# A change to a kernel

A Trainium2 kernel in Tile. Each change is traced through the code before it is run; then its result is given, and at the end why.

## The inputs

From the reference program:

~~~python
kernel_name = 'mk_adj_resnorm_d2_adj_512_b29884'
def setup_inputs(seed: int = 0):
    np.random.seed(seed)
    _w = jnp.asarray
    def _rec_inputs():
        import jax
        import jax.numpy as jnp
        _gk = jax.random.key(seed)
        x = -0.0005207 + 1.001 * jax.random.normal(jax.random.fold_in(_gk, 1), (4096, 512), jnp.float32)
        _a = jax.random.bernoulli(jax.random.fold_in(_gk, 2), 0.0078125, (4096, 4096))
        _af = _a.astype(jnp.float32)
        adj = _af
        return x, adj
    x, adj = _rec_inputs()
    def _L0_gnn_setup():
        import jax, jax.numpy as jnp
        import numpy as np
        N = 4096
        IN = 512
        D = 128
        H = 4
        SLOPE = 0.2
        NEG = -1e+30
        key = jax.random.key(seed)
        ks = jax.random.split(key, 8)
        stdv = 1.0 / np.sqrt(H * D)
        inputs = jax.random.normal(ks[0], (N, IN), jnp.float32)
        adjacency = jax.random.randint(ks[1], (N, N), 0, 2).astype(jnp.float32)
        weight = jax.random.uniform(ks[2], (IN, H * D), jnp.float32, -stdv, stdv)
        weight_u = jax.random.uniform(ks[3], (H, D, 1), jnp.float32, -1.0, 1.0)
        weight_v = jax.random.uniform(ks[4], (H, D, 1), jnp.float32, -1.0, 1.0)
        bias = jax.random.uniform(ks[5], (1, H * D), jnp.float32, -stdv, stdv)
        proj_w = jax.random.normal(ks[6], (IN, H * D), jnp.float32) * 0.02
        proj_b = jnp.zeros((H * D,), jnp.float32)
        return {'inputs': inputs, 'adjacency': adjacency, 'weight': weight, 'weight_u': weight_u, 'weight_v': weight_v, 'bias': bias, 'proj_w': proj_w, 'proj_b': proj_b}
    _L0_gnn_all = _L0_gnn_setup()
    _L0_gnn_in = {k: v for k, v in _L0_gnn_all.items() if k in ('weight', 'weight_u', 'weight_v', 'bias', 'proj_w', 'proj_b', )}
    del _L0_gnn_all
    def _L1_gnn_setup():
        import jax, jax.numpy as jnp
        import numpy as np
        N = 4096
        INPUT_DIM = 512
        KEY_DIM = 64
        OUT_DIM = 512
        N_HEADS = 8
        IDENTITY_BIAS = 0.01
        MASK_VAL = 1e+16
        def _xavier(key, shape, gain=np.sqrt(2.0)):
            std = gain * np.sqrt(2.0 / (shape[-2] + shape[-1]))
            return jax.random.normal(key, shape, dtype=jnp.float32) * np.float32(std)
        key = jax.random.key(seed)
        kx, ka, kk, kq, kv, ko = jax.random.split(key, 6)
        node_matrix = jax.random.normal(kx, (N, INPUT_DIM), dtype=jnp.float32)
        adjacency_matrix = jax.random.bernoulli(ka, 0.01, (N, N)).astype(jnp.float32)
        Wks = _xavier(kk, (N_HEADS, INPUT_DIM, KEY_DIM))
        Wqs = _xavier(kq, (N_HEADS, INPUT_DIM, KEY_DIM))
        Wvs = _xavier(kv, (N_HEADS, INPUT_DIM, KEY_DIM))
        Wo = _xavier(ko, (N_HEADS, KEY_DIM, OUT_DIM))
        return {'node_matrix': node_matrix, 'adjacency_matrix': adjacency_matrix, 'Wks': Wks, 'Wqs': Wqs, 'Wvs': Wvs, 'Wo': Wo}
    _L1_gnn_all = _L1_gnn_setup()
    _L1_gnn_in = {k: v for k, v in _L1_gnn_all.items() if k in ('Wks', 'Wqs', 'Wvs', 'Wo', )}
    del _L1_gnn_all
    return {
        "x": x,
        "adj": adj,
        "L0_gnn_weight": _L0_gnn_in["weight"],
        "L0_gnn_weight_u": _L0_gnn_in["weight_u"],
        "L0_gnn_weight_v": _L0_gnn_in["weight_v"],
        "L0_gnn_bias": _L0_gnn_in["bias"],
        "L0_gnn_proj_w": _L0_gnn_in["proj_w"],
        "L0_gnn_proj_b": _L0_gnn_in["proj_b"],
        "L1_gnn_Wks": _L1_gnn_in["Wks"],
        "L1_gnn_Wqs": _L1_gnn_in["Wqs"],
        "L1_gnn_Wvs": _L1_gnn_in["Wvs"],
        "L1_gnn_Wo": _L1_gnn_in["Wo"],
    }
~~~

## The kernel

This version passes the check below. Parts that the changes do not touch are left out, as marked.

~~~python
from contextlib import ExitStack
import concourse.bass as bass
import concourse.tile as tile
from concourse import mybir
from concourse.masks import make_identity
from concourse._compat import with_exitstack
F32 = mybir.dt.float32
BF16 = mybir.dt.bfloat16
I32 = mybir.dt.int32
F8 = mybir.dt.float8e4
AF = mybir.ActivationFunctionType
ALU = mybir.AluOpType
AX = mybir.AxisListType
DRAM = bass.MemoryType.DRAM
PSUM = bass.MemoryType.PSUM
P = 128
# ... lines 17 to 22 left out
F_MAX = 40.0
SUM_MIN = 1e-20
SUM_MAX = 1e30
class Later:
# ... lines 27 to 29 left out
    def at(self, steps, fn):
        self.todo.append((self.n + steps, fn))
    def step(self):
        self.n += 1
        due = [fn for n, fn in self.todo if n <= self.n]
        self.todo = [(n, fn) for n, fn in self.todo if n > self.n]
        for fn in due:
            fn()
# ... lines 38 to 57 left out
):
    nc = tc.nc
    N, D = x.shape
    H0, D0, _ = weight_u.shape
    H1, _, KD = wks.shape
    NT = N // P
    NG = NT // 4
    KC = D // P
    PW = 1024
    NP = N // PW
    BT = PW // P
    LA = 6
    HP = P // KD
    const = ctx.enter_context(tc.tile_pool(name="gconst", bufs=1))
    small = ctx.enter_context(tc.tile_pool(name="gsmall", bufs=3))
    dram = ctx.enter_context(tc.tile_pool(name="gdram", bufs=1, space=DRAM))
# ... lines 74 to 78 left out
    x1_d = [dram.tile([P, D], F32, name=f"x1_d{i}") for i in range(NT)]
# ... lines 80 to 103 left out
    def attention(heads, width, values, front, finish, ring, work, psum, copy_engine):
        pending = []
        state = {}
        def drain():
            if pending:
                pending.pop(0)()
        def products(i, h, c, k, pt):
            def go():
                o = state[i]["o"]
                for b in range(4):
                    j = c * BT + k * 4 + b
                    nc.tensor.matmul(o[:, h * width:(h + 1) * width], pt[:, b, :],
                                     values[:, j, h * width:(h + 1) * width],
                                     start=(j == 0), stop=(j == NT - 1))
                if h == heads - 1 and j == NT - 1:
                    s = state.pop(i)
                    finish(i, s["o"], s["nm"], s["sums"])
            return go
        def back(i, h, c):
            s = state[i]
            if h == 0 and c == 0:
                s["o"] = psum.tile([P, heads * width], F32, name="o_ps", bufs=1)
            z = s.pop((h, c))
            nc.scalar.activation(z, z, AF.Exp, bias=s["nm"][:, h:h + 1], scale=1.0,
                                 accum_out=s["sums"][:, h, c:c + 1])
            for k in range(BT // 4):
# ... lines 130 to 133 left out
                pt = work.tile([P, 4, P], F32, name="pt", bufs=3)
                if copy_engine(k) == "scalar":
                    nc.scalar.activation(pt, p, AF.Copy)
                else:
                    nc.vector.tensor_copy(pt, p)
                drain()
                pending.append(products(i, h, c, k, pt))
        steps = [(i, h, c) for i in range(NT) for h in range(heads) for c in range(NP)]
        for n in range(len(steps) + LA):
            if n < len(steps):
                i, h, c = steps[n]
                if h == 0 and c == 0:
                    state[i] = {
                        "nm": small.tile([P, heads], F32, name="nm"),
                        "sums": small.tile([P, heads, NP], F32, name="sums"),
                    }
                if c == 0:
                    mx = small.tile([P, NP], F32, name="mx")
# ... lines 152 to 154 left out
                if c == NP - 1:
                    nc.vector.tensor_reduce(state[i]["nm"][:, h:h + 1], mx, AX.X, ALU.max,
# ... lines 157 to 161 left out
    def one_over_sums(sums, heads):
        total = small.tile([P, heads], F32, name="total")
        nc.vector.tensor_reduce(total, sums, AX.X, ALU.add)
        rinv = small.tile([P, heads], F32, name="rinv")
        nc.vector.reciprocal(rinv, total)
        return rinv
    with tc.tile_pool(name="l0", bufs=1) as l0:
        support = l0.tile([P, NT, D], F32, name="support")
        f1_b = l0.tile([P, H0, N], F32, name="f1_b")
        f2 = l0.tile([P, NT, H0], F32, name="f2")
        with tc.tile_pool(name="l0s", bufs=2) as sp, \
                tc.tile_pool(name="l0sp", bufs=2, space=PSUM) as ps:
# ... lines 174 to 189 left out
            for g in range(NG):
                if g + 1 < NG:
                    load_x(g + 1)
                xg = xs.pop(g)
                xT = sp.tile([P, KC, 4 * P], F32, name="xT")
                transpose_group(xT, xg, ps, "t_ps")
                f1 = sp.tile([P, 4, H0], F32, name="f1")
                for t in range(4):
                    i = 4 * g + t
                    s_ps = ps.tile([P, D], F32, name="s_ps")
                    for c in range(KC):
                        nc.tensor.matmul(s_ps, xT[:, c, t * P:(t + 1) * P], w_sb[:, c, :],
                                         start=(c == 0), stop=(c == KC - 1))
                    b_ps = ps.tile([P, D], F32, name="b_ps")
# ... lines 204 to 206 left out
                    nc.scalar.activation(support[:, i, :], s_ps, AF.Copy)
                    for k, f in ((0, f1[:, t, :]), (1, f2[:, i, :])):
# ... lines 209 to 211 left out
                        nc.vector.tensor_reduce(f, prod, AX.X, ALU.add)
# ... lines 213 to 216 left out
                for h in range(H0):
                    p = ps.tile([P, 4, P], F32, name="f_ps")
# ... lines 219 to 221 left out
                    nc.scalar.activation(f1_b[:, h, g * 4 * P:(g + 1) * 4 * P],
                                         p.rearrange("p t r -> p (t r)"), AF.Copy)
        with tc.tile_pool(name="l0w", bufs=2) as wp, \
                tc.tile_pool(name="l0r", bufs=LA + 2) as ring, \
                tc.tile_pool(name="l0p", bufs=1, space=PSUM) as ps:
            adjs = {}
            bases = {}
            def load_adj(i, c):
                adjs[i, c] = wp.tile([P, PW], F32, name="adj_sb", bufs=NP + 1)
                nc.sync.dma_start(adjs[i, c], adj[i * P:(i + 1) * P, c * PW:(c + 1) * PW])
            def front0(i, h, c, z, m):
                if i == 0 and h == 0:
                    load_adj(0, c)
                if h == 1 and c == 0:
                    bases[i] = wp.tile([P, D], F32, name="y0")
# ... lines 237 to 242 left out
                pen = wp.tile([P, PW], F32, name="pen")
                nc.vector.tensor_scalar(pen, z, 0.0, NEG, op0=ALU.is_equal, op1=ALU.mult)
                nc.vector.tensor_tensor_reduce(z, z, pen, 1.0, LOWEST, ALU.add, ALU.max, m)
                if h == H0 - 1:
                    del adjs[i, c]
                    if i + 1 < NT:
                        load_adj(i + 1, c)
            def finish0(i, o, nm, sums):
# ... lines 251 to 253 left out
                agg = wp.tile([P, H0, D0], F32, name="agg", bufs=1)
                nc.vector.tensor_mul(agg, o.rearrange("p (h d) -> p h d", h=H0),
                                     rinv[:, :, None].to_broadcast([P, H0, D0]))
                y = bases.pop(i)
                nc.vector.tensor_add(y, y, agg.rearrange("p h d -> p (h d)"))
                layernorm(y, y)
                nc.sync.dma_start(x1_d[i], y)
            attention(H0, D0, support, front0, finish0, ring, wp, ps, lambda k: "scalar")
    with tc.tile_pool(name="l1", bufs=1) as l1:
        kT = l1.tile([P, KC, N], F32, name="kT")
        v = l1.tile([P, NT, D], F32, name="v")
        wo_sb = l1.tile([P, KC, D], F32, name="wo_sb")
        nc.scalar.dma_start(wo_sb, wo.rearrange("(c a) k e -> (a k) c e", a=HP))
        with tc.tile_pool(name="l1s", bufs=2) as sp, \
                tc.tile_pool(name="l1sp", bufs=2, space=PSUM) as ps:
            w3 = {}
            for name, src in (("wk", wks), ("wv", wvs), ("wq", wqs)):
                w3[name] = sp.tile([P, KC, H1, KD], F32, name=name, bufs=1)
# ... lines 272 to 276 left out
            def load_x1(g):
                x1s[g] = sp.tile([P, 4, D], F32, name="x1_sb")
                for t in range(4):
                    nc.sync.dma_start(x1s[g][:, t, :], x1_d[4 * g + t])
            load_x1(0)
            for g in range(NG):
                if g + 1 < NG:
                    load_x1(g + 1)
                xT = sp.tile([P, KC, 4 * P], F32, name="x1T", bufs=1)
                transpose_group(xT, x1s.pop(g), ps, "t_ps")
                qg = sp.tile([P, KC, 4 * P], F32, name="q_sb", bufs=1)
                for m in range(KC):
                    k_ps = ps.tile([P, 4 * P], F32, name="k_ps")
# ... lines 290 to 293 left out
                    q_ps = ps.tile([P, 4 * P], F32, name="q_ps")
# ... lines 295 to 297 left out
                    nc.scalar.activation(qg[:, m, :], q_ps, AF.Copy, scale=float(KD) ** -0.5)
                nc.sync.dma_start(q_d[g], qg.rearrange("p c (t r) -> p c t r", r=P))
                for t in range(4):
                    v_ps = ps.tile([P, D], F32, name="v_ps")
# ... lines 302 to 304 left out
                    nc.scalar.activation(v[:, 4 * g + t, :], v_ps, AF.Copy)
        with tc.tile_pool(name="l1w", bufs=2) as wp, \
                tc.tile_pool(name="l1r", bufs=LA + 2) as ring, \
                tc.tile_pool(name="l1p", bufs=1, space=PSUM) as ps:
            pens = {}
            qs = {}
            x1t = {}
            def load_q(i):
                qs[i] = wp.tile([P, KC, P], F32, name="qT")
                nc.sync.dma_start(qs[i], q_d[i // 4][:, :, i % 4, :])
            def load_pen(i, c):
                a = wp.tile([P, PW], F32, name="pen_sb", bufs=NP + 1)
# ... lines 317 to 321 left out
                nc.gpsimd.tensor_scalar(a, a, -1.0, MASK_VAL, op0=ALU.add, op1=ALU.mult)
                if diag:
                    nc.vector.scalar_tensor_tensor(a[:, d:d + P], ident, IDENTITY_BIAS,
                                                   a[:, d:d + P], op0=ALU.mult, op1=ALU.add)
                pens[i, c] = a
            def front1(i, h, c, z, m):
# ... lines 328 to 331 left out
                if h == 1 and c == 0:
                    x1t[i] = wp.tile([P, D], F32, name="y1")
                    nc.sync.dma_start(x1t[i], x1_d[i])
                    if i + 1 < NT:
                        load_q(i + 1)
                a = (h % HP) * KD
                s_ps = ps.tile([P, PW], F32, name="s_ps", bufs=2)
                for b in range(PW // 512):
                    j = c * PW + b * 512
                    nc.tensor.matmul(s_ps[:, b * 512:(b + 1) * 512], qs[i][a:a + KD, h // HP, :],
                                     kT[a:a + KD, h // HP, j:j + 512], start=True, stop=True)
                nc.vector.tensor_tensor_reduce(z, s_ps, pens[i, c], 1.0, LOWEST, ALU.add, ALU.max,
                                               m)
                if h == H1 - 1:
                    del pens[i, c]
                    if i + 1 < NT:
                        load_pen(i + 1, c)
            def finish1(i, o, nm, sums):
                rinv = one_over_sums(sums, H1)
                o_sb = wp.tile([P, H1, KD], F32, name="o_sb", bufs=1)
                nc.vector.tensor_mul(o_sb, o.rearrange("p (h d) -> p h d", h=H1),
                                     rinv[:, :, None].to_broadcast([P, H1, KD]))
                flat = o_sb.rearrange("p h d -> p (h d)")
                t_ps = ps.tile([P, KC, P], F32, name="m_ps")
                for c in range(KC):
                    nc.tensor.transpose(t_ps[:, c, :], flat[:, c * P:(c + 1) * P], ident)
                oT = wp.tile([P, KC, P], F32, name="oT", bufs=1)
                nc.vector.tensor_copy(oT, t_ps)
                y_ps = ps.tile([P, D], F32, name="m_ps")
                for c in range(KC):
                    nc.tensor.matmul(y_ps, oT[:, c, :], wo_sb[:, c, :],
                                     start=(c == 0), stop=(c == KC - 1))
                y = x1t.pop(i)
                nc.vector.tensor_add(y, y, y_ps)
                layernorm(y, y)
                nc.sync.dma_start(out[i * P:(i + 1) * P, :], y)
            attention(H1, KD, v, front1, finish1, ring, wp, ps,
# ... lines 369 to 386 left out
):
    nc = tc.nc
    N, D = x.shape
    H0, D0, _ = weight_u.shape
    H1, _, KD = wks.shape
    NT = N // P
    G = 512
    NG = N // G
    GT = G // P
    KC = D // P
    HP = P // KD
    NP1 = H1 // HP
    CH = 8
    NCH = NT // CH
# ... lines 401 to 405 left out
    NCJ = NT // CJ
    BK = 3
    MS = 64
    MA = 32
    ctx.enter_context(tc.manual_schedule())
    main = ctx.enter_context(ExitStack())
    const = main.enter_context(tc.tile_pool(name="const", bufs=1))
    small = main.enter_context(tc.tile_pool(name="small", bufs=6))
    dram = main.enter_context(tc.tile_pool(name="dram", bufs=1, space=DRAM))
    ident = const.tile([P, P], F32, name="ident")
    make_identity(nc, ident)
    minus_half = const.tile([P, 1], F32, name="minus_half")
    nc.gpsimd.memset(minus_half, -0.5)
    ones = const.tile([P, KD], F32, name="ones")
    nc.gpsimd.memset(ones, 1.0)
    ident_e = const.tile([P, P], F32, name="ident_e")
    nc.vector.tensor_scalar(ident_e, ident, 1.0100501670841679, None, op0=ALU.mult)
    most = const.tile([P, NG * NP1], F32, name="most")
    total = const.tile([P, NG * NP1], F32, name="total")
    base_d = [dram.tile([P, D], F32, name=f"base_d{i}") for i in range(NT)]
    x1_d = [dram.tile([P, D], F32, name=f"x1_d{i}") for i in range(NT)]
    sup_d = [dram.tile([P, NT, W0], F32, name=f"sup_d{h}") for h in range(H0)]
    fr_d = [dram.tile([2, H0, W], F32, name=f"fr_d{w}") for w in range(NW)]
    adj_d = [[dram.tile([W, CJ * P], BF16, name=f"adj_d{w}_{c}") for c in range(NCJ)]
             for w in range(NW)]
    x1T_d = [dram.tile([P, KC, G], F32, name=f"x1T_d{g}") for g in range(NG)]
    k_d = [[dram.tile([P, 2, G], F32, name=f"k_d{m}_{c}") for c in range(NCH)]
           for m in range(NP1)]
    v_d = [[dram.tile([P, CH, P], F32, name=f"v_d{m}_{c}") for c in range(NCH)]
           for m in range(NP1)]
    q_d = [[dram.tile([P, G], F32, name=f"q_d{m}_{g}") for g in range(NG)]
           for m in range(NP1)]
    def on_all_partitions(src, n):
        return bass.AP(tensor=src.tensor, offset=src.offset, ap=[[0, P], [1, n]])
    def normal_factors(y):
        st = small.tile([P, 6], F32, name="bn_st")
        nc.vector.bn_stats(st, y)
        mv = small.tile([P, 2], F32, name="bn_mv")
        nc.vector.bn_aggr(mv, st)
        ve = small.tile([P, 1], F32, name="bn_ve")
        nc.gpsimd.tensor_scalar(ve, mv[:, 1:2], EPS, None, op0=ALU.add)
        rs = small.tile([P, 1], F32, name="bn_rs")
        nc.gpsimd.tensor_tensor(rs, ve, minus_half, op=ALU.pow)
        nb = small.tile([P, 1], F32, name="bn_nb")
# ... lines 450 to 458 stand in the diff
    with tc.tile_pool(name="l0", bufs=NG) as l0, \
            tc.tile_pool(name="l0t", bufs=NCJ) as adjT_p, \
            tc.tile_pool(name="l0w", bufs=2) as wp, \
            tc.tile_pool(name="op", bufs=6, space=PSUM) as op:
        LA = 3
        fs, dj, sup, stage, adjT = {}, {}, {}, {}, {}
        fr_t, agg_t, az_t, o_t, p_t = {}, {}, {}, {}, {}
        pools = [(adjT_p, wp), None]
        passes = [(w, h) for w in range(NW) for h in range(H0)]
        steps = [(w, h, j) for w, h in passes for j in range(NT)]
        def narrow(w, c):
            if w:
                token = small.tile([P, 1], F32, name="token")
                nc.vector.memset(token, 0.0)
                seen = small.tile([P, 1], F32, name="seen")
                nc.gpsimd.tensor_copy(seen, token)
            nc.gpsimd.dma_start(adj_d[w][c],
                                adj[w * W:(w + 1) * W, c * CJ * P:(c + 1) * CJ * P])
        def turn_in0(w, c):
            stage[w, c] = adjT_p.tile([P, CJ, W], BF16, name="stage", bufs=2)
            nc.sync.dma_start_transpose(stage[w, c], adj_d[w][c])
        def shrink(w, c, k):
            if k == 0:
                adjT[w, c] = pools[w % 2][0].tile([P, CJ, W], F8, name="adjT", bufs=NCJ)
            nc.scalar.activation(adjT[w, c][:, k, :], stage[w, c][:, k, :], AF.Copy,
                                 saturate=False)
        def values(n, g):
            sup[n, g] = pools[n % 2][1].tile([P, GT, W0], F32, name="sup_t", bufs=NG)
            return sup[n, g]
        def load_fr(w, h):
            fr_t[w, h] = wp.tile([P, 2, W], F32, name="fr_t")
# ... lines 490 to 494 left out
        def front(w, h, j):
            fr = fr_t[w, h]
            if j % 2 == 0:
                z = wp.tile([P, 2, W], F8, name="z")
# ... lines 499 to 502 left out
                az = wp.tile([P, 2, W], F8, name="az")
                nc.vector.tensor_tensor(
                    az.bitcast(I32), adjT[w, j // CJ][:, j % CJ:j % CJ + 2, :].bitcast(I32),
                    z.bitcast(I32), op=ALU.bitwise_and)
                az_t[w, h, j // 2] = az
            p = wp.tile([P, W], F32, name="p", bufs=LA + 1)
# ... lines 509 to 512 left out
        with tc.tile_pool(name="l0s", bufs=2) as sp:
# ... lines 514 to 533 left out
            def factors(g, s4):
# ... lines 535 to 541 left out
                nc.scalar.activation(fr[:, 0], src, AF.Copy)
                nc.scalar.activation(fr[:, 1], src, AF.Exp, scale=1.0 - SLOPE)
                flat = fs[g].rearrange("p k t h -> p k (t h)")
                nc.vector.tensor_reduce(span[:, g, 0:2], flat, AX.X, ALU.max)
                nc.vector.tensor_reduce(span[:, g, 2:4], flat, AX.X, ALU.min)
# ... lines 547 to 555 left out
                def rest():
                    p = op.tile([P, G], F32, name="o_ps")[0:2 * H0 * GT, 0:P]
# ... lines 558 to 560 left out
                    r0 = g * G % W
                    nc.sync.dma_start(
                        fr_d[g * G // W][:, :, r0:r0 + G].rearrange(
                            "k h (t r) -> (k h) t r", r=P), row)
                later.at(3, rest)
            beside = {}
            for c in range(NCJ):
                beside.setdefault(3 * c + 1, []).append(lambda c=c: narrow(0, c))
                beside.setdefault(3 * c + 6, []).append(lambda c=c: turn_in0(0, c))
                beside.setdefault(3 * c + 8, []).append(lambda c=c: [shrink(0, c, k) for k in (0, 1)])
                beside.setdefault(3 * c + 9, []).append(lambda c=c: [shrink(0, c, k) for k in (2, 3)])
            beside.setdefault(NT // 2, []).append(lambda: load_fr(0, 0))
            beside.setdefault(NT - 2, []).append(lambda: [front(*u) for u in steps[0:LA]])
            xTs = {}
            def turn_x(g, c):
                if c == 0:
                    xTs[g] = sp.tile([P, KC, G], F32, name="xT")
# ... lines 578 to 583 left out
                else:
                    nc.scalar.activation(dst, p.rearrange("p t r -> p (t r)"), AF.Copy)
            for c in range(KC):
                turn_x(0, c)
            for g in range(NG):
                xg = [xs[g * GT + t] for t in range(GT)]
                xT = xTs.pop(g)
                if g == 0:
                    nc.gpsimd.tensor_add(bb[:, 0, :], bb[:, 0, :], bb[:, 1, :])
                for t in range(GT):
                    nc.gpsimd.tensor_tensor(xg[t], xg[t], bb[:, 0, :], op=ALU.add)
                fs[g] = l0.tile([P, 2, GT, H0], F32, name="f")
                s4 = sp.tile([P, GT, H0, W0], F32, name="s4")
                for t in range(GT):
                    i = g * GT + t
                    if t == 1 and g + 2 < NG:
# ... lines 600 to 602 left out
                    s_ps = op.tile([P, G], F32, name="o_ps")
                    for c in range(KC):
                        nc.tensor.matmul(s_ps, xT[:, c, t * P:(t + 1) * P], w_sb[c],
                                         start=(c == 0), stop=(c == KC - 1))
                    if g + 1 < NG and t == GT - 1:
                        turn_x(g + 1, t)
                    b_ps = op.tile([P, G], F32, name="o_ps")
# ... lines 610 to 612 left out
                    if g + 1 < NG and t < GT - 1:
                        turn_x(g + 1, t)
                    nc.scalar.activation(s4[:, t, :, 0:D0],
                                         s_ps.rearrange("p (h d) -> p h d", h=H0), AF.Copy)
                    for k in range(2):
# ... lines 618 to 621 left out
                        nc.vector.tensor_reduce(fs[g][:, k, t, :], prod, AX.X, ALU.add)
                    base = sp.tile([P, D], F32, name="base", bufs=4)
                    nc.vector.tensor_tensor(base, b_ps, xg[t], op=ALU.add)
                    nc.sync.dma_start(base_d[i], base)
                    later.step()
                factors(g, s4)
            later.flush()
        turn_p = right.enter_context(wait_by_tile("turn", 2, side="right"))
        wk = turn_p.tile([P, KC, H1, KD], F32, name="wk", bufs=1)
# ... lines 631 to 633 left out
        def load_xT(g):
            xTs[g] = turn_p.tile([P, KC, G], F32, name="xT1")
            nc.sync.dma_start(xTs[g], x1T_d[g])
        with wait_by_tile("l0v", 2) as vp:
            pools[1] = vp, vp
            def beside_unit(w, h, j):
                n = w * H0 + h
                if j == 2 * LA and n + 1 < len(passes):
                    w1, h1 = passes[n + 1]
                    load_fr(w1, h1)
                    for g in range(NG):
                        nc.sync.dma_start(values(n + 1, g), sup_d[h1][:, g * GT:(g + 1) * GT, :])
                u = h * NT + j
# ... lines 647 to 655 left out
                elif u % 4 == 0 and NT <= u < NT + 4 * KC:
                    load_w(wk, wks, (u - NT) // 4)
                elif h == H0 - 1 and j in (NT // 2, NT // 2 + CJ):
                    load_xT((j - NT // 2) // CJ)
            def finish(w, h, o):
# ... lines 661 to 663 left out
                def invert(k):
                    width = min(BK, WT - k * BK)
                    den = small.tile([P, BK], F32, name="den")
                    nc.vector.tensor_scalar(den[:, 0:width], o[k][:, 0:width, D0], 1e-30, None,
                                            op0=ALU.max)
                    rinv[k] = small.tile([P, BK], F32, name="rinv")
                    nc.vector.reciprocal(rinv[k][:, 0:width], den[:, 0:width])
                def divide(t):
                    k, b = t // BK, t % BK
                    nc.scalar.activation(agg_t[w][:, t, h, :], o[k][:, b, 0:D0], AF.Copy,
                                         scale=rinv[k][:, b:b + 1])
                for k in range(len(o)):
                    later.at(2, lambda k=k: invert(k))
                for t in range(WT):
                    later.at(4 + t, lambda t=t: divide(t))
                    if h == H0 - 1:
                        later.at(5 + t, lambda t=t: add_base(w, t))
                        later.at(12 + 3 * t // 2, lambda t=t: close(w, t))
            def add_base(w, t):
                nc.gpsimd.dma_start(agg_t[w][:, t].rearrange("p h d -> p (h d)"),
                                    base_d[w * WT + t], accum_op=ALU.add)
            def close(w, t):
# ... lines 686 to 688 left out
                def normalise():
                    nc.scalar.activation(y, y, AF.Identity, bias=nb, scale=rs)
                    nc.sync.dma_start(x1_d[i], y)
                later.at(6, normalise)
                later.at(8 if w + 1 < NW else 11, lambda: turn(y, i))
            def turn(y, i):
# ... lines 695 to 697 left out
                later.at(2, lambda: turned(p, i))
            def turned(p, i):
                x1T = turn_p.tile([P, KC, P], F32, name="x1T", bufs=4)
                nc.scalar.activation(x1T, p, AF.Copy)
                nc.sync.dma_start(x1T_d[i // GT][:, :, i % GT * P:(i % GT + 1) * P], x1T)
            for n, (w, h, j) in enumerate(steps):
                if n + LA < len(steps):
                    beside_unit(*steps[n + LA])
                    front(*steps[n + LA])
                if j == 0:
                    o_t[w, h] = [op.tile([P, G], F32, name="o_ps")[:, 0:BK * W0].rearrange(
                        "p (b d) -> p b d", b=BK) for _ in range((WT + BK - 1) // BK)]
                o = o_t[w, h]
                p = p_t.pop((w, h, j))
                s = sup[w * H0 + h, j // GT][:, j % GT, :]
                for t in range(WT):
                    nc.tensor.matmul(o[t // BK][:, t % BK, :], p[:, t * P:(t + 1) * P], s,
                                     start=(j == 0 and t % BK == 0), stop=(j == NT - 1),
                                     skip_group_check=True)
                if j == NT - 1:
                    finish(w, h, o_t.pop((w, h)))
                later.step()
            for _ in range(4 + WT):
                later.step()
    with wait_by_tile("l1", 1) as l1, wait_by_tile("l1a", 2) as lp, \
# ... lines 723 to 729 stand in the diff
        def load_adjT(g, c):
            at[g, c] = lp.tile([P, CH, G], BF16, name="adjT1", bufs=NCH + 2)
            for n in range(0, CH, CJ):
                turn_in(at[g, c][:, n:n + CJ, :], g, c * CH + n)
# ... lines 734 to 740 stand in the diff
                d = mdt[g][:, t, t * P:(t + 1) * P]
                nc.vector.tensor_tensor(d, d, ident_e, op=ALU.max)
        def load_kv(g, m, c):
            kt[g, m, c] = lp.tile([P, 2 * G], F32, name="k_sb", bufs=3)
            nc.sync.dma_start(kt[g, m, c], k_d[m][c].rearrange("p a r -> p (a r)"))
            vt[g, m, c] = lp.tile([P, CH, P], F32, name="v_sb", bufs=3)
            nc.sync.dma_start(vt[g, m, c], v_d[m][c])
        def load_q(g, m):
            qt[g, m] = lp.tile([P, G], F32, name="q_sb")
            nc.sync.dma_start(qt[g, m], q_d[m][g])
        def score(g, m, j):
            s = ps.tile([P, HP, G], F32, name="s_ps")
            a = j % CH * P
            k = kt[g, m, j // CH]
            for c in range(0, P, MS):
                for e in range(HP):
                    r = slice(e * KD, (e + 1) * KD)
                    nc.tensor.matmul(s[c:c + MS, e, :], k[r, a + c:a + c + MS],
                                     qt[g, m][r, :], start=True, stop=True)
            return s
        first = {}
        with wait_by_tile("l1s", 2) as sp:
            wq = sp.tile([P, KC, H1, KD], F32, name="wq", bufs=1)
            wv = sp.tile([P, KC, H1, KD], F32, name="wv", bufs=1)
# ... lines 765 to 768 left out
            def keys_or_queries(g, w, dst):
                for m in range(0, NP1, 2):
                    s = ps.tile([P, HP, G], F32, name="s_ps")
# ... lines 772 to 775 left out
                    kq = sp.tile([P, HP, G], F32, name="kq")
                    if w is wk:
                        nc.vector.tensor_copy(kq, s)
                    else:
                        nc.scalar.activation(kq, s, AF.Copy, scale=float(KD) ** -0.5)
                    for n in range(2):
                        nc.sync.dma_start(dst[m + n][g // 2][:, g % 2, :] if w is wk
                                          else dst[m + n][g], kq[:, n, :])
                    later.step()
                    later.step()
            def all_values(g):
                vg = sp.tile([P, GT, D], F32, name="vg")
                for t in range(0, GT, 2):
                    at_end = g == NG - 1 and t == GT - 2
                    if at_end:
                        for n in range(3):
                            first[n] = score(0, 0, n)
                            nc.scalar.activation(first[n], first[n], AF.Exp)
                        v2 = [xp.tile([P, GT, P], F32, name="x_ps").rearrange("p t r -> p (t r)")
                              for _ in range(2)]
                    else:
                        v2 = ps.tile([P, HP, G], F32, name="s_ps")
# ... lines 798 to 802 left out
                    nc.scalar.activation(vg[:, t, :], v2[0], AF.Copy)
                    if at_end:
                        nc.scalar.activation(vg[:, t + 1, :], v2[1], AF.Copy)
                    else:
                        nc.vector.tensor_copy(vg[:, t + 1, :], v2[1])
                    later.step()
                    later.step()
                for m in range(NP1):
# ... lines 811 to 814 left out
            for g in range(NG):
                if g and g + 1 < NG:
                    load_xT(g + 1)
                if g == NG - 3:
# ... lines 819 to 822 left out
                if g == NG - 2:
                    for c in range(1, NCH):
                        load_adjT(0, c)
                if g == NG - 1:
                    finish_md(0)
                if g > 1:
                    keys_or_queries(g, wk, k_d)
                keys_or_queries(g, wq, q_d)
                all_values(g)
                xTs.pop(g)
            later.flush()
        right.close()
        with wait_by_tile("l1w", 2) as wp, wait_by_tile("l1o", 1, space=PSUM) as op:
            NB = 3
            later = Later()
            pairs = [(g, m) for g in range(NG) for m in range(NP1)]
            units = [(g, m, j) for g, m in pairs for j in range(NT)]
            index = {u: n for n, u in enumerate(units)}
            def loads(u):
                n = index[u]
                g, m, j = u
                if j % CH == 0:
                    if n + CH < len(units):
                        g1, m1, j1 = units[n + CH]
                        if j1 == 0:
                            load_q(g1, m1)
# ... lines 849 to 923 stand in the diff
                def rest():
                    nc.scalar.activation(den, r, AF.Copy, accum_out=most[:, n:n + 1])
                    nc.gpsimd.tensor_tensor(on_t[g][:, m, :], o_sb.pop((g, m)), r, op=ALU.mult)
                for t in range(GT):
                    later.at(1 + t, lambda t=t: invert(t))
# ... lines 929 to 951 stand in the diff
                    nc.scalar.activation(y, y, AF.Identity, bias=nb, scale=rs)
                    nc.sync.dma_start(out[i * P:(i + 1) * P, :], y)
                later.at(wait, normalise)
            per_pair = [list(range(j, min(j + NB, NT))) for j in range(0, NT, NB)]
            n_short = 6
# ... lines 957 to 969 stand in the diff
                    weigh(*u, su)
                if extra_tile:
                    close1(*extra_tile, extra[:, 1, :], wait)
                if extra_sum:
                    divide(*extra_sum, extra[:, 0, :])
                for u in batch:
                    add_up(*u)
                for g, m, j in last:
                    products(g, m, j)
# ... lines 979 to 985 stand in the diff
                for js in per_pair if n + 1 < len(pairs) else last_pair:
                    whole = len(js) == NB
# ... lines 988 to 1031 stand in the diff
                       wvs, wo, out)
_INS = ['x', 'adj', 'L0_gnn_weight', 'L0_gnn_weight_u', 'L0_gnn_weight_v', 'L0_gnn_bias',
        'L0_gnn_proj_w', 'L0_gnn_proj_b', 'L1_gnn_Wks', 'L1_gnn_Wqs', 'L1_gnn_Wvs', 'L1_gnn_Wo']
_OUTS = [((4096, 512), 'float32')]
def kernel(**inputs):
    import numpy as _np
    import concourse.bacc as _bacc
    import concourse.tile as _tile
    from concourse import mybir as _mybir
    from concourse.bass_utils import run_bass_kernel_spmd as _run
    nc = _bacc.Bacc("TRN2", target_bir_lowering=False, num_devices=1)
    arrays, args = {}, []
    for name in _INS:
        a = _np.ascontiguousarray(inputs[name])
        arrays[f"in_{name}_dram"] = a
        args.append(nc.dram_tensor(f"in_{name}_dram", a.shape, _mybir.dt.from_np(a.dtype), kind="ExternalInput").ap())
    for i, (shape, dtype) in enumerate(_OUTS):
        dt = _mybir.dt.from_np(_np.dtype(dtype))
        args.append(nc.dram_tensor(f"out_{i}_dram", shape, dt, kind="ExternalOutput").ap())
    with _tile.TileContext(nc) as tc:
        tile_gat_then_masked_attention(tc, *args)
    r = _run(nc, [arrays], core_ids=[0])
    got = tuple(r.results[0][f"out_{i}_dram"] for i in range(len(_OUTS)))
    return got[0]
~~~

## The check

Each version is built for the chip and then run in the instruction-level simulator with its race detector on. The run must end, and the outputs must be finite and agree with the reference within bounds. A version can fail by a data race, a semaphore race, a deadlock, NaN or inf, wrong values, a read of memory that it has not written, or a refusal by the build. The simulator fills memory that was never written with NaN and refuses most reads of bytes that still belong to an earlier tile. Tile gives a tile its slot at its first write; tiles of one tag take their slots in the order in which the code first writes them, while other ready work may be reordered; a deadlock over slots is found when the kernel is built. The race detector takes semaphore waits and drains, with what follows from them, as order. Queue order serves between TensorE's matmuls and transposes, except in the row-tile case below; on another engine it does not order a compute instruction's write after an earlier compute instruction's read, whatever the distance. It also counts as data races, when nothing orders them, two engines on one PSUM bank and 32-partition quadrant, reads included; two matmuls from different row tiles of one tiling mode into one bank and quadrant; and two Pool instructions in which different Q7 cores both read or both write the same 16 partitions, the cores being counted from each operand's start partition. A wait on an engine's compute instruction covers its earlier compute instructions. Most reads of SBUF or PSUM bytes last written under another tensor's name are refused, padding included.

## Change 1, to the kernel above

~~~diff
--- before.py
+++ after.py
@@ -450,9 +450,27 @@
         nc.gpsimd.tensor_tensor(nb, mv[:, 0:1], rs, op=ALU.mult)
         nc.gpsimd.tensor_scalar(nb, nb, -1.0, None, op0=ALU.mult)
         return rs, nb
+    def count_ok(count):
+        ok = small.tile([P, 8], F32, name="ok")
+        ends = small.tile([P, 6], F32, name="ends")
+        for n, op in ((0, ALU.max), (2, ALU.min)):
+            nc.vector.tensor_reduce(ends[:, 2 + n:4 + n],
+                                    span[:, :, n:n + 2].rearrange("p g k -> p k g"), AX.X, op)
+        nc.vector.tensor_reduce(ends[:, 0:1], total, AX.X, ALU.add)
+        nc.vector.tensor_reduce(ends[:, 1:2], most, AX.X, ALU.add)
+        for n, (value, limit, op) in enumerate((
+                (ends[:, 2:3], F_MAX, ALU.is_le), (ends[:, 3:4], F_MAX, ALU.is_le),
+                (ends[:, 4:5], -F_MAX, ALU.is_ge), (ends[:, 5:6], -F_MAX, ALU.is_ge),
+                (ends[:, 0:1], SUM_MAX, ALU.is_le), (ends[:, 1:2], 1.0 / SUM_MIN, ALU.is_le))):
+            nc.vector.tensor_scalar(ok[:, n:n + 1], value, limit, None, op0=op)
+        all_ok = small.tile([P, 1], F32, name="all_ok")
+        nc.vector.tensor_reduce(all_ok, ok[:, 0:6], AX.X, ALU.min)
+        nc.tensor.matmul(count, all_ok, ones[:, 0:1], start=True, stop=True)
+        nc.vector.tensor_copy(counted, count)
     def wait_by_tile(name, bufs, **kw):
         return tc.tile_pool(name=name, bufs=bufs, reuse_waits="tile", **kw)
     span = const.tile([P, NG, 4], F32, name="span")
+    counted = const.tile([1, 1], I32, name="counted")
     right = main.enter_context(ExitStack())
     xp = right.enter_context(tc.tile_pool(name="xp", bufs=2, space=PSUM, side="right"))
     later = Later()
@@ -723,7 +741,7 @@
             wait_by_tile("l1p", 3, space=PSUM) as ps:
         wo_sb = l1.tile([P, KC, D], F32, name="wo_sb")
         nc.scalar.dma_start(wo_sb, wo.rearrange("(c a) k e -> (a k) c e", a=HP))
-        kt, vt, qt, at, mdt, pt, q_sum, o_t, o_sb, a_sum, on_t = ({} for _ in range(11))
+        kt, vt, qt, at, mdt, pt, pw, q_sum, o_t, o_sb, on_t = ({} for _ in range(11))
         def turn_in(dst, g, j0):
             r = g * G % W
             nc.sync.dma_start_transpose(dst, adj_d[g * G // W][j0 // CJ][r:r + G, :])
@@ -734,7 +752,7 @@
         def load_md(g):
             mdb = lp.tile([P, GT, G], BF16, name="mdb", bufs=1)
             turn_in(mdb, g, g * GT)
-            mdt[g] = lp.tile([P, GT, G], F32, name="md")
+            mdt[g] = lp.tile([P, GT, G], F32, name="md", bufs=1)
             nc.gpsimd.dma_start(mdt[g], mdb)
         def finish_md(g):
             for t in range(GT):
@@ -849,75 +867,78 @@
                         load_kv(g1, m1, j1 // CH)
                     if m == NP1 - 1 and g + 1 < NG:
                         load_adjT(g + 1, j // CH)
-                if m == 1 and j == 0 and g + 1 < NG:
+                if m == NP1 - 1 and j == min(g * GT + 7, NT - 2) and g + 1 < NG:
                     load_md(g + 1)
-                if m == 2 and j == 0 and g + 1 < NG:
-                    finish_md(g + 1)
+                if m == 0 and g and j == (g - 1) * GT:
+                    finish_md(g)
             def scores(g, m, j):
                 loads((g, m, j))
                 return first[index[g, m, j]] if index[g, m, j] in first else score(g, m, j)
-            def both_heads(j):
-                return j % 2 == 0 and j % 16 != 14
             def weigh(g, m, j, s):
                 if index[g, m, j] not in first:
                     nc.scalar.activation(s, s, AF.Exp)
-                p = wp.tile([P, HP, G], F32, name="p1", bufs=10)
+                p = wp.tile([P, HP, G], F32, name="p1", bufs=16)
                 if j // GT == g:
                     mask = mdt[g][:, j % GT, None, :]
                 else:
                     mask = at[g, j // CH][:, j % CH, None, :]
                 nc.vector.tensor_tensor(p, s, mask.to_broadcast([P, HP, G]), op=ALU.mult)
-                pt[g, m, j] = p
+                pt[g, m, j] = pw[g, m, j] = p
+            def kind(g, m, i):
+                if i == 0:
+                    return None
+                if i % 4 == 3 or (g, m) == pairs[-1] and i >= NT // 2 - 4:
+                    return nc.vector
+                return nc.gpsimd
             def add_up(g, m, j):
-                if j < 2:
+                if j % 2 == 0:
                     return
-                p = pt[g, m, j]
-                if j == 2:
+                a, b = pt.pop((g, m, j - 1)), pt.pop((g, m, j))
+                who = kind(g, m, j // 2)
+                def first():
                     q_sum[g, m] = wp.tile([P, HP, G], F32, name="q_sum")
+                    nc.gpsimd.tensor_tensor(q_sum[g, m], a, b, op=ALU.add)
+                def join():
+                    if who is nc.vector:
+                        nc.vector.tensor_tensor(a, a, b, op=ALU.add)
+                    else:
+                        nc.gpsimd.dma_start(a, b, accum_op=ALU.add)
+                def add():
                     q = q_sum[g, m]
-                    nc.gpsimd.tensor_tensor(q, pt[g, m, 0], p, op=ALU.add)
-                    nc.gpsimd.tensor_tensor(q[:, 1, :], q[:, 1, :], pt[g, m, 1][:, 1, :],
-                                            op=ALU.add)
+                    nc.gpsimd.tensor_tensor(q, q, a, op=ALU.add)
+                if who is None:
+                    later.at(1, first)
                     return
-                q = q_sum[g, m]
-                if both_heads(j):
-                    nc.gpsimd.tensor_tensor(q, q, p, op=ALU.add)
-                    return
-                nc.gpsimd.tensor_tensor(q[:, 1, :], q[:, 1, :], p[:, 1, :], op=ALU.add)
-                if j == 3:
-                    a_sum[g, m] = op.tile([P, G], F32, name="a_ps")
-                    nc.vector.tensor_tensor(a_sum[g, m], pt[g, m, 1][:, 0, :], p[:, 0, :],
-                                            op=ALU.add)
+                later.at(2, join)
+                if (g, m, j) == units[-1]:
+                    last_sum.append(a)
                 else:
-                    a = a_sum[g, m]
-                    nc.vector.tensor_tensor(a, a, p[:, 0, :], op=ALU.add)
-                if j == NT - 1:
-                    part = wp.tile([P, G], F32, name="a_sb")
-                    nc.scalar.activation(part, a_sum.pop((g, m)), AF.Copy)
-                    later.at(5, lambda: nc.vector.tensor_tensor(q[:, 0, :], q[:, 0, :], part,
-                                                                op=ALU.add))
+                    later.at(3 if who is nc.vector else 4, add)
+            last_sum = []
             def products(g, m, j):
                 if j == 0:
-                    o_t[g, m] = op.tile([P, G], F32, name="o1_ps")
+                    o_t[g, m] = op.tile([P, 2, G], F32, name="o1_ps")
                 o = o_t[g, m]
-                p = pt[g, m, j]
+                p = pw.pop((g, m, j))
                 v = vt[g, m, j // CH]
-                for c in range(0, P, MA):
-                    r = slice(c, c + MA)
-                    nc.tensor.matmul(o[r, :], v[:, j % CH, r], p[:, c // KD, :],
-                                     start=(j == 0), stop=(j == NT - 1))
-            def all_sums(g, m, s):
-                q = q_sum.pop((g, m))
-                for c in range(0, P, MA):
-                    nc.tensor.matmul(s[c:c + MA, :], ones[:, 0:MA], q[:, c // KD, :],
-                                     start=True, stop=True)
+                for n in range(2):
+                    r = slice(n * MS, (n + 1) * MS)
+                    for e in range(HP):
+                        c = slice(e * KD, (e + 1) * KD)
+                        nc.tensor.matmul(o[c, n, :], v[r, j % CH, c], p[r, e, :],
+                                         start=(j == 0), stop=(j == NT - 1))
+            def all_sums(qs, s):
+                for n, q in enumerate(qs):
+                    for c in range(0, P, MA):
+                        nc.tensor.matmul(s[c:c + MA, :], ones[:, 0:MA], q[:, c // KD, :],
+                                         start=(n == 0), stop=(n == len(qs) - 1))
             def divide(g, m, s):
                 if m == 0:
                     on_t[g] = wp.tile([P, NP1, G], F32, name="on")
                 n = index[g, m, 0] // NT
-                den = wp.tile([P, G], F32, name="den1")
+                den = wp.tile([P, G], F32, name="den1", bufs=1)
                 nc.scalar.activation(den, s, AF.Copy, accum_out=total[:, n:n + 1])
-                r = wp.tile([P, G], F32, name="r1")
+                r = wp.tile([P, G], F32, name="r1", bufs=1)
                 def invert(t):
                     a = slice(t * P, (t + 1) * P)
                     nc.vector.reciprocal(r[:, a], den[:, a])
@@ -929,23 +950,25 @@
                 later.at(GT + 2, rest)
             def divide_at_once(g, m, s):
                 n = index[g, m, 0] // NT
-                r = wp.tile([P, G], F32, name="r1")
+                r = wp.tile([P, G], F32, name="r1", bufs=1)
                 o = o_sb.pop((g, m))
                 for t in range(GT):
                     a = slice(t * P, (t + 1) * P)
                     nc.vector.reciprocal(r[:, a], s[:, a])
                     nc.vector.tensor_tensor(on_t[g][:, m, a], o[:, a], r[:, a], op=ALU.mult)
                 for src, sums in ((s, total), (r, most)):
-                    den = wp.tile([P, G], F32, name="den1")
+                    den = wp.tile([P, G], F32, name="den1", bufs=1)
                     nc.scalar.activation(den, src, AF.Copy, accum_out=sums[:, n:n + 1])
             def project(g, t, s, ms=range(NP1)):
                 for m in ms:
                     nc.tensor.matmul(s, on_t[g][:, m, t * P:(t + 1) * P], wo_sb[:, m, :],
                                      start=(m == 0), stop=(m == NP1 - 1))
+            def load_y(g, t):
+                y_t[g, t] = wp.tile([P, D], F32, name="y1", bufs=5)
+                nc.sync.dma_start(y_t[g, t], x1_d[g * GT + t])
             def close1(g, t, s, wait=6):
                 i = g * GT + t
-                y = wp.tile([P, D], F32, name="y1", bufs=4)
-                nc.sync.dma_start(y, x1_d[i])
+                y = y_t.pop((g, t))
                 nc.vector.tensor_tensor(y, y, s, op=ALU.add)
                 rs, nb = normal_factors(y)
                 def normalise():
@@ -957,13 +980,15 @@
             ends = [NB * n - (n > n_short) for n in range(len(per_pair) + 1)]
             last_pair = [list(range(a, b)) for a, b in zip(ends, ends[1:])]
             tiles = [(g, t) for g in range(NG) for t in range(GT)]
-            last = []
+            last, y_t = [], {}
             def step(batch, extra_sum, extra_tile, wait=6):
                 got = [scores(*u) for u in batch]
+                if extra_tile and extra_tile not in y_t:
+                    load_y(*extra_tile)
                 if extra_sum or extra_tile:
                     extra = ps.tile([P, HP, G], F32, name="s_ps")
                 if extra_sum:
-                    all_sums(*extra_sum, extra[:, 0, :])
+                    all_sums([q_sum.pop(extra_sum)], extra[:, 0, :])
                 if extra_tile:
                     project(*extra_tile, extra[:, 1, :])
                 for u, su in zip(batch, got):
@@ -979,7 +1004,9 @@
                 for g, m, j in last:
                     if j == NT - 1:
                         o_sb[g, m] = wp.tile([P, G], F32, name="o_sb")
-                        nc.scalar.activation(o_sb[g, m], o_t.pop((g, m)), AF.Copy)
+                        o = o_t.pop((g, m))
+                        nc.scalar.activation(o_sb[g, m], o[:, 0, :], AF.Copy)
+                        nc.vector.tensor_tensor(o_sb[g, m], o_sb[g, m], o[:, 1, :], op=ALU.add)
                 last[:] = batch
                 later.step()
             for n, (g, m) in enumerate(pairs):
@@ -988,44 +1015,29 @@
                     step([(g, m, j) for j in js],
                          None if whole or n < 1 else pairs[n - 1],
                          None if whole or n < NP1 + 1 else tiles[n - NP1 - 1])
+            for t in tiles[-5:]:
+                load_y(*t)
             step([], None, None)
-            for _ in range(3):
+            later.step()
+            step([], None, tiles[-5], 2)
+            y_ps = ps.tile([P, HP, G], F32, name="s_ps")
+            den_ps = ps.tile([P, HP, G], F32, name="s_ps")
+            o_ps = op.tile([P, 2, G], F32, name="o1_ps")
+            y_ps = [y_ps[:, 0, :], y_ps[:, 1, :], o_ps[:, 0, :], o_ps[:, 1, :]]
+            project(*tiles[-4], y_ps[0], range(NP1 - 1))
+            all_sums([q_sum.pop(pairs[-1]), last_sum[0]], den_ps[:, 0, :])
+            for n in range(1, GT):
+                project(*tiles[n - GT], y_ps[n], range(NP1 - 1))
+            divide_at_once(*pairs[-1], den_ps[:, 0, :])
+            for n in range(GT):
+                project(*tiles[n - GT], y_ps[n], [NP1 - 1])
+            for n in range(GT):
+                close1(*tiles[n - GT], y_ps[n], 1)
+                if n == 0:
+                    count_ok(den_ps[0:1, 1, 0:1])
                 later.step()
-            step([], None, tiles[-5], 2)
-            den_ps = ps.tile([P, HP, G], F32, name="s_ps")[:, 0, :]
-            all_sums(*pairs[-1], den_ps)
-            y_ps = [op.tile([P, G], F32, name=name) for name in ("o1_ps", "a_ps")]
-            for n in range(2):
-                project(*tiles[n - 4], y_ps[n], range(NP1 - 1))
-            divide_at_once(*pairs[-1], den_ps)
-            for n in range(2):
-                project(*tiles[n - 4], y_ps[n], [NP1 - 1])
-                close1(*tiles[n - 4], y_ps[n], 2)
-                later.step()
-            for t in tiles[-2:]:
-                step([], None, t, 2)
             later.flush()
-    with tc.tile_pool(name="fin", bufs=1) as fin, \
-            tc.tile_pool(name="finp", bufs=1, space=PSUM) as ps:
-        ok = fin.tile([P, 8], F32, name="ok")
-        ends = fin.tile([P, 6], F32, name="ends")
-        for n, op in ((0, ALU.max), (2, ALU.min)):
-            nc.vector.tensor_reduce(ends[:, 2 + n:4 + n],
-                                    span[:, :, n:n + 2].rearrange("p g k -> p k g"), AX.X, op)
-        nc.vector.tensor_reduce(ends[:, 0:1], total, AX.X, ALU.add)
-        nc.vector.tensor_reduce(ends[:, 1:2], most, AX.X, ALU.add)
-        for n, (value, limit, op) in enumerate((
-                (ends[:, 2:3], F_MAX, ALU.is_le), (ends[:, 3:4], F_MAX, ALU.is_le),
-                (ends[:, 4:5], -F_MAX, ALU.is_ge), (ends[:, 5:6], -F_MAX, ALU.is_ge),
-                (ends[:, 0:1], SUM_MAX, ALU.is_le), (ends[:, 1:2], 1.0 / SUM_MIN, ALU.is_le))):
-            nc.vector.tensor_scalar(ok[:, n:n + 1], value, limit, None, op0=op)
-        all_ok = fin.tile([P, 1], F32, name="all_ok")
-        nc.vector.tensor_reduce(all_ok, ok[:, 0:6], AX.X, ALU.min)
-        count = ps.tile([1, 1], F32, name="count")
-        nc.tensor.matmul(count, all_ok, ones[:, 0:1], start=True, stop=True)
-        count_i = fin.tile([1, 1], I32, name="count_i")
-        nc.vector.tensor_copy(count_i, count)
-        number = nc.values_load(count_i[0:1, 0:1], min_val=0, max_val=P)
+    number = nc.values_load(counted[0:1, 0:1], min_val=0, max_val=P)
     main.close()
     with tc.If(number < P):
         general_layers(tc, x, adj, weight, weight_u, weight_v, bias, proj_w, proj_b, wks, wqs,
~~~

### Trace

**Step 1. Hunks in order.**
- `count_ok`: the old `fin` block becomes a function, with `ok`, `ends`, `all_ok` in `small`; `counted` is an I32 tile in `const`.
- Dictionaries: `pw` added, `a_sum` removed.
- `md` goes to `bufs=1`.
- `loads`: `load_md(g+1)` moves to m=3, `finish_md(g)` to m=0.
- `p1` goes from 10 to 16 slots; `kind` and `add_up` sum pairs by VectorE or an accumulating DMA, then GpSimd; tag `a_ps` goes.
- `products`: `o1_ps` becomes [128,2,512], with 64×64 tiles; `all_sums` takes a list.
- `den1`, `r1` go to `bufs=1`; `y1` to 5, loaded by `load_y`.
- `o_sb` is the sum of two banks.
- The tail is rewritten; `values_load` reads `counted`.

**Step 2. Constants.** NT=32, G=512, NG=8, GT=4, KD=64, HP=2, NP1=4, CH=8, MS=64, NB=3. `per_pair` is [0,1,2]…[27,28,29],[30,31]: 11 steps. `ends` = 0,3,…,18,20,23,26,29,32, so `last_pair` has its short batch [18,19] in the middle.

**Step 3. PSUM banks.** `s_ps` takes 3×2=6 banks. `op` held `o1_ps` and `a_ps`, one bank each; it now holds one two-bank tile. The total stays 8, with `xp` released by `right.close()`.

**Step 4. SBUF per partition.**
- `md`: 8 KiB, one slot fewer, −8.
- `p1`: 4 KiB ×6, +24.
- `a_sb`: 2×2, −4.
- `den1` −2, `r1` −2, `y1` +2.

Pool `l1w` becomes p1 64, q_sum 8, on 16, den1 2, r1 2, y1 10, o_sb 4 = 106 KiB. Beside it stand wo_sb 8, adjT1 6×8=48, mdb 4, md 8, k_sb 12, v_sb 12, q_sb 4 = 96. The sum is 202 KiB = 206,848 bytes.

`const` adds 512+512+256 for ident, ident_e, ones, and about 128+128+128+32+32 for the rest: about 1,730 bytes. `small` has roughly 11 tags × 6 × 32 = 2,112 bytes or slightly more. The total is near 210,700 against about 208 KiB. It fits by about 2 KiB on the printed tiles.

**Step 5. `products`: do row tiles collide?** `o[c, n, :]` with `r = slice(n*64, (n+1)*64)` sends rows 0–63 to bank 0 and rows 64–127 to bank 1. Each row tile always has its own bank. In a bank, e=0 writes partitions 0–63 and e=1 writes 64–127. The Trainium skill, "PSUM — Partial Sum Buffer", states that a first matmul clears bits only on the quadrants it writes, so the four groups are independent. `v[r, …]` and `p[r, e, :]` start on the same partition. Bank 0 plus bank 1 gives the full sum over 128 keys, and `tensor_tensor(o_sb, o_sb, o[:, 1, :])` has one PSUM input.

**Step 6. A 128-row write after 64-row writes?** In the tail, `project` writes `o_ps` banks with K=128 after `products`. `o_ps` is a new tile of tag `o1_ps`; it waits on the release of the old tile, whose ScalarE and VectorE readers followed the last `products`. That chain supplies order.

**Step 7. `md` with one slot.** `mdt[g]` is read where `j // GT == g`.
- g=0: last read at (0,3,3); load at j=7.
- g=5: reads 20–23; load at 27.
- g=6: reads 24–27; load at min(31,30)=30, in batch [30,31], after the batch [27,28,29] was weighed.

`load_md(g+1)` sets the new key `mdt[g+1]`, and all readers of the old tile come earlier in the code, so no cycle forms. `finish_md(g)` runs at j=4(g−1), four units ahead of the first read at 4g; for g=1 it runs at j=0, after the load in pair (0,3).

**Step 8. In-place join against `products`.** `join` overwrites `a` = p[j−1]. With `add_up` in step s, `at(2, join)` fires at the end of step s+1. `products` for batch s is written in step s+1, before `later.step()`. So the TensorE read of `a` precedes the write in the code, and Tile's write-after-read tracking covers it. For the last unit, `step([], None, None)` writes the products and then fires `join`. The accumulating DMA is issued from GpSimd, its required engine, with fp32 SBUF on both sides.

**Step 9. Order of sums.** Step 0 handles j=1: `first` fires at the end of step 0 and creates `q_sum`. j=3 and j=5 in step 1 give `add` at the end of step 4. For j=31, i=15 and 15%4=3, so VectorE joins; `add` fires at the end of step 12, which is step 1 of the next pair. j=29 (i=14, step 9) also adds at the end of step 12. `q_sum.pop(pairs[n-1])` comes in step 10 of the next pair, or step 6 in the last pair. Both are later. All 16 pairs of units are summed once.

**Step 10. Slots of `p1`.** When `weigh` of step s is written, adds from steps up to s−4 are written. Live tiles: steps s−3…s, at most 12, plus one `a` held over from step s−4. That is 13 of 16.

**Step 11. Last pair.** Batches [26,27,28] at step 9 and [29,30,31] at step 10; i≥12 uses VectorE. j=27 adds at the end of step 11. j=29 joins at 11 and adds at 12, which is the bare `later.step()`. j=31 joins at 11 and lands in `last_sum`. `all_sums([q, last_sum[0]], …)` comes after step 13. Its four column tiles write separate quadrants, each opened at n=0.

**Step 12. `den1`, `r1`.** `rest` reads `r` and rewrites `den` 6 steps after `divide`; the next `divide` is 11 steps away. For pairs[30], `divide` runs in step 6 and `rest` at the end of step 11, before `divide_at_once`. There the two `den1` tiles follow each other on ScalarE through release.

**Step 13. `y1`.** n=31 closes tiles[26] in step 6, and `normalise` fires at the end of step 11. The five loads tiles[27..31] are written after step 10, so the fifth needs the slot of tiles[26], whose `normalise` and store are written one step later. The older tiles[22..25] freed the other four slots. The fifth load is on `nc.sync`, and so is the releasing `dma_start(out…, y)`.

**Step 14. Checking the timing of step 13.** `close1` calls `later.at(wait, normalise)` with wait=6 during step 6; `at(1)` fires at the end of step 6, so `at(6)` fires at the end of step 11. The count holds: six `y1` tiles are live in code order against five slots. If the SP queue keeps code order, the fifth load waits for a slot whose release stands behind it: a deadlock at build. The check states that other ready work may be reordered, which would let the store pass the load. The kernel enters `tc.manual_schedule()`, whose name points to code order.

**Step 15. Is the short batch where assumed?** `ends[n] = 3n − (n > 6)`: ends[6]=18, ends[7]=20. The batch [18,19] has index 6. Steps 6 to 10 supply five `later.step()` calls, one short of six. The body of `normalise` and its `later.at(wait, normalise)` are printed, so the overlap stands.

**Step 16. `count_ok`.** The count goes to bank 1 of `den_ps`, unwritten before; ScalarE reads bank 0 only. `total` and `most` have all 32 columns written by then, the last in `divide_at_once`. `s_ps` slots: `y_ps`, `den_ps` and the earlier `extra`, three. `project(…, [NP1-1])` continues open groups with start false, each in its own bank.

**Step 17. Forecast.** Banks, space and sums close. The one fault found is the sixth live `y1` tile: the load of tiles[31] needs a release that depends on a later store on the same queue. Under a code-order schedule the build should report a deadlock; with reordering it passes. Tight SBUF ranks second.

Verdict before the run: it deadlocks (chance of passing: 33 in 100).

### Result

The version deadlocked.

~~~text
DeadlockException: Deadlock detected!
Tile y1_25390 (needed by I-25391, InstDMACopy from kernel.py::968) is waiting for a slot of tag 'y1' (without tag= or offset=, a tile's tag is its name) of pool 'l1w' (bufs=5); all of that tag's slots are held by y1_25178, y1_25382, y1_25384, y1_25386, y1_25388.
If the tiles on a line above must be live at the same time, raise bufs= for their tag or give some of them another tag.
  line 1063, in kernel: with _tile.TileContext(nc) as tc:
~~~

## Trying a fix

Steps 13 and 14 found this: y1_25390 is the load for tiles[31], y1_25178 is the tile for tiles[26], and y1_25382 to y1_25388 are those for tiles[27] to tiles[30]. A repair must write the fifth load after the pending normalise, since a sixth slot would take scarce SBUF.

~~~diff
--- before.py
+++ after.py
@@ -1016,7 +1016,8 @@
                          None if whole or n < 1 else pairs[n - 1],
                          None if whole or n < NP1 + 1 else tiles[n - NP1 - 1])
-            for t in tiles[-5:]:
+            for t in tiles[-5:-1]:
                 load_y(*t)
             step([], None, None)
+            load_y(*tiles[-1])
             later.step()
             step([], None, tiles[-5], 2)
~~~

The step with no batch supplies the sixth later.step(), so the store of tiles[26] is now written before the load of tiles[31]. At most five y1 tiles are then live in code order, and every tile is loaded before close1 pops it. No space is added. The risk left is a fault that the deadlock hid: the new tail and accumulating DMAs have not yet run. Chance of passing: 77 in 100.

The patched version passed the check.

The run confirms that with the fifth load written after the pending `normalise` the build completes and the whole check passes, though the patched version was not run on a chip. The patch cures the fault for the check. It gives up one thing: the load of `tiles[31]` is no longer issued ahead of the step without a batch. The pass also shows that the `y1` tiles fit in SBUF with the rest at `bufs=5`; whether a sixth slot would fit was not run. So the "must" in the text before the patch is not shown: the message itself names a higher `bufs=` as another way.

## Why change 1 failed

The rule comes from the message and the code: tag `y1` has `bufs=5`, and a sixth tile gets a slot only when an earlier one is released. In this kernel, which enters `tc.manual_schedule()`, the store did not pass the waiting load on the same queue, so the tile's last reader, here the store in `normalise`, has to be written ahead of that load. Before the change each load sat inside `close1`, so no block of five loads ran ahead of pending stores, although `wait=6` stood there too.

On a chip. The build stops while the instructions are being ordered, so no program exists and nothing reaches a chip.

The trace in hindsight. Steps 13 to 15 decided it, by the real cause.

Step 12 is false in "the next `divide` is 11 steps away": from step 10 of n=30 to step 6 of n=31 it is 7 steps. `rest` still fires first, at the end of step 4.

Step 14 left open whether the store could pass the load; the result settles that it did not. Step 6 rested on assumed release order, which the pass bears out for the check. Tight SBUF, ranked second in step 17, is no fault: the patched version keeps the same tiles and passes.

To carry over. When first writes of a pool tag are hoisted in a kernel whose schedule keeps code order, count the deferred steps to confirm that at each of them at most `bufs` tiles, the new one included, still have uses to be written, including where an irregular last iteration shifts the schedule. Earlier tiles may still be in use when a block of loads begins, as here for the first four, so long as a slot is free for each load.
